# A change to a kernel

A Trainium2 kernel in Tile for eight cores. Each change is traced through the code before it is run; then its result is given, and at the end why.

## The inputs

From the reference program:

~~~python
kernel_name = 'mk_seq_postln_d1_jaxref_r2_810fc7'
_drawn_inputs = setup_float32
def setup_float32(seed: int=0):
    np.random.seed(seed)
    _w = jnp.asarray
    def _L0_attn_setup():
        import jax, jax.numpy as jnp
        import numpy as np
        NUM_HEADS = 16
        key = jax.random.key(0)
        kx, kq, kk, kv = jax.random.split(key, 4)
        N, S, D = (2, 2048, 512)
        scale = 1.0 / np.sqrt(D)
        x = jax.random.normal(kx, (N, S, D), dtype=jnp.float32)
        Wq = jax.random.normal(kq, (D, D), dtype=jnp.float32) * scale
        Wk = jax.random.normal(kk, (D, D), dtype=jnp.float32) * scale
        Wv = jax.random.normal(kv, (D, D), dtype=jnp.float32) * scale
        return {'x': x, 'Wq': Wq, 'Wk': Wk, 'Wv': Wv}
    _L0_attn_in = _L0_attn_setup()
    def _L0_ffn_setup():
        import jax, jax.numpy as jnp
        import numpy as np
        MAX_VAL = 100.0
        key = jax.random.key(0)
        k1, k2, k3 = jax.random.split(key, 3)
        B, S, D_IN, D_OUT = (4, 4096, 512, 512)
        x = jax.random.normal(k1, (B, S, D_IN), dtype=jnp.float32)
        weights = jax.random.normal(k2, (D_OUT, D_IN), dtype=jnp.float32)
        scale = jnp.ones((D_OUT,), dtype=jnp.float32)
        bias = jax.random.normal(k3, (D_OUT,), dtype=jnp.float32)
        return {'x': x, 'weights': weights, 'scale': scale, 'bias': bias}
    _L0_ffn_in = _L0_ffn_setup()
    _d = {'L0_attn_x': _L0_attn_in['x'], 'L0_attn_Wq': _L0_attn_in['Wq'], 'L0_attn_Wk': _L0_attn_in['Wk'], 'L0_attn_Wv': _L0_attn_in['Wv'], 'L0_ffn_weights': _L0_ffn_in['weights'], 'L0_ffn_scale': _L0_ffn_in['scale'], 'L0_ffn_bias': _L0_ffn_in['bias']}
    _x0 = _d['L0_attn_x']
    _d['L0_attn_x'] = jax.random.normal(jax.random.fold_in(jax.random.key(0), 1), (4, 2048, 512), dtype=_x0.dtype)
    del _x0
    return _d
def setup_float32(seed=0):
    import zlib
    import numpy as np
    out = dict(_drawn_inputs(seed))
    spreads = {'L0_ffn_scale': (1.0, 0.2)}
    factors = {}
    for name, (base, spread) in spreads.items():
        noise = np.random.default_rng([zlib.crc32(name.encode()), seed]).standard_normal(out[name].shape)
        drawn = base * np.exp(spread * noise) if base else spread * noise
        out[name] = jnp.asarray(drawn.astype(out[name].dtype))
    for name, factor in factors.items():
        out[name] = (out[name] * factor).astype(out[name].dtype)
    return out
def setup_inputs():
    return {k: jnp.asarray(v).astype(jnp.bfloat16) for k, v in setup_float32(0).items()}
~~~

## The kernel

This version passes the check below.

~~~python
from concourse import mybir, bass
from concourse.libnrt import PhysicalAddress, get_dma_mask_from_physical, logical_to_physical_core_id
N_CORES = 8
BLOCKS = [(0, 0, 512), (0, 512, 256), (0, 768, 256), (1, 0, 256), (1, 256, 256), (1, 512, 256),
          (2, 0, 256), (2, 256, 256), (3, 0, 256), (3, 256, 256), (2, 512, 256), (3, 512, 256),
          (1, 768, 256), (2, 768, 256), (3, 768, 128), (3, 896, 128)]
RING = 24
SW = 15
def input_shard_spec():
    return {}
def kernel(tc, ins, outs):
    nc = tc.nc
    bf = mybir.dt.bfloat16
    f32 = mybir.dt.float32
    ACT = mybir.ActivationFunctionType
    ALU = mybir.AluOpType
    ET = mybir.EngineType
    PSUM = bass.MemoryType.PSUM
    x = ins["L0_attn_x"]
    Wq, Wk, Wv = ins["L0_attn_Wq"], ins["L0_attn_Wk"], ins["L0_attn_Wv"]
    Wf, fs, fb = ins["L0_ffn_weights"], ins["L0_ffn_scale"], ins["L0_ffn_bias"]
    out = outs[0]
    out_rows = out[:, :, :].rearrange("n s d -> (n s) d").rearrange("(r t p) d -> t p r d", r=8, p=128)
    of = out[:, :, :].rearrange("n s d -> (n s) d")
    scale = 1.0 / (32.0 ** 0.5)
    xf = x[:, :, :].rearrange("n s d -> (n s) d")
    pid = nc.sync.partition_id()
    own = nc.sync.snap(pid * 1024)
    oth = nc.sync.snap((pid // 2) * 2048 + ((pid + 1) % 2) * 1024)
    import contextlib
    with contextlib.ExitStack() as es:
        ces = es.enter_context(contextlib.ExitStack())
        const = es.enter_context(tc.tile_pool(name="const", bufs=1))
        work = es.enter_context(tc.tile_pool(name="work", bufs=3))
        psA = es.enter_context(tc.tile_pool(name="psA", bufs=1, space=PSUM))
        p1s = contextlib.ExitStack()
        psB = {"w": 2}
        psO = es.enter_context(tc.tile_pool(name="psO", bufs=1, space=PSUM))
        psB["p"] = p1s.enter_context(tc.tile_pool(name="psB1", bufs=1, space=PSUM))
        Wqk = const.tile([128, 8, 512], bf, name="Wqk")
        WqT, WkT = Wqk[:, 0:4, :], Wqk[:, 4:8, :]
        WvT = const.tile([128, 4, 512], bf, name="WvT")
        WfT = const.tile([128, 4, 512], bf, name="WfT")
        xTs = [const.tile([128, 8, 512], bf, name=f"xT{j}") for j in range(2)]
        xT = [xTs[j // 2][:, 4 * (j % 2):4 * (j % 2) + 4, :] for j in range(4)]
        KT = const.tile([128, 4, 2048], bf, name="KT")
        QT = const.tile([128, 4, 1024], bf, name="QT")
        V = const.tile([128, 16, 512], bf, name="V")
        ring = const.tile([128, RING, 512], bf, name="ring")
        xr = const.tile([128, 8, 512], bf, name="xr")
        w0 = [ring[:, 16 + i, :] for i in range(3)]
        scb = const.tile([128, 512], bf, name="scb")
        brow = const.tile([128, 512], bf, name="brow")
        orow = const.tile([128, 128], bf, name="orow")
        ident = const.tile([128, 128], bf, name="ident")
        sel = const.tile([128, 4], bf, name="sel")
        ones = const.tile([128, 32], bf, name="ones")
        rall = const.tile([128, 128], f32, name="rall")
        mhalf = const.tile([128, 4], f32, name="mhalf")
        epst = const.tile([128, 1], f32, name="epst")
        nc.scalar.preload_act_table_set("natural_log_exp_and_others")
        nc.sync.dma_start(out=w0[0], in_=Wk[0:128, :])
        nc.sync.dma_start(out=w0[1], in_=Wq[0:128, :])
        nc.sync.dma_start(out=xr[:, 0:4, :], in_=xf[bass.ds(own, 512), :].rearrange("(t p) d -> p t d", p=128))
        nc.sync.dma_start(out=w0[2], in_=Wv[0:128, :])
        def load_wT(dst, src, r0, r1):
            for c in range(4):
                nc.sync.dma_start_transpose(dst[:, c, r0:r1], src[r0:r1, c * 128:(c + 1) * 128])
        def load_xT(ck):
            base = own if ck < 2 else oth
            for c in range(4):
                nc.sync.dma_start_transpose(xT[ck][:, c, :],
                                            xf[bass.ds(base + (ck % 2) * 512, 512), c * 128:(c + 1) * 128])
        load_xT(1)
        load_xT(2)
        load_xT(3)
        load_wT(WqT, Wq, 128, 512)
        load_wT(WkT, Wk, 128, 512)
        load_wT(WvT, Wv, 128, 512)
        load_wT(WfT, Wf, 0, 512)
        nc.sync.dma_start(out=xr[:, 4:8, :], in_=xf[bass.ds(own + 512, 512), :].rearrange("(t p) d -> p t d", p=128))
        warm = const.tile([128, 256], bf, name="warm")
        nc.vector.memset(warm[:], 0.0)
        nc.gpsimd.memset(ident[:], 0.0)
        nc.gpsimd.affine_select(out=ident[:], in_=ident[:], compare_op=ALU.not_equal, fill=1.0,
                                base=0, pattern=[[-1, 128]], channel_multiplier=1)
        nc.vector.memset(ones[:], 1.0)
        nc.vector.memset(mhalf[:], -0.5)
        nc.vector.memset(epst[:], 1e-5)
        nc.gpsimd.memset(sel[:], 0.0)
        nc.gpsimd.affine_select(out=sel[:], in_=sel[:], compare_op=ALU.not_equal, fill=1.0,
                                base=0, pattern=[[-32, 4]], channel_multiplier=1)
        nc.vector.memset(brow[:], 0.0)
        nc.vector.memset(orow[:], 0.0)
        nc.vector.memset(orow[0:1, :], 1.0)
        nc.gpsimd.dma_start(out=brow[0:1, :], in_=fb[:].rearrange("(a d) -> a d", a=1))
        nc.gpsimd.dma_start(out=scb[:], in_=fs[:].rearrange("(a d) -> a d", a=1).to_broadcast([128, 512]))
        late = []
        def later(fn):
            late.append(fn)
        def run_late():
            while late:
                late.pop(0)()
        late2 = []
        def later2(fn):
            late2.append(fn)
        def run_late2():
            run_late()
            while late2:
                late2.pop(0)()
        def misc(shape=(128, 512)):
            run_late()
            return psO.tile(list(shape), f32, name="misc", tag="misc")
        def proj_K(g, ck, ps=None):
            p = ps if ps is not None else misc()
            for c in range(4):
                nc.tensor.matmul(p[:, :], lhsT=WkT[:, c, g * 128:(g + 1) * 128], rhs=xT[ck][:, c, :],
                                 start=(c == 0), stop=(c == 3))
            later(lambda: nc.vector.tensor_copy(KT[:, g, ck * 512:(ck + 1) * 512], p[:, :]))
        def proj_Q(g, j, act=False, ps=None):
            p = ps if ps is not None else misc()
            for c in range(4):
                nc.tensor.matmul(p[:, :], lhsT=WqT[:, c, g * 128:(g + 1) * 128], rhs=xT[j][:, c, :],
                                 start=(c == 0), stop=(c == 3))
            if act:
                nc.scalar.copy(QT[:, g, j * 512:(j + 1) * 512], p[:, :])
            else:
                later(lambda: nc.vector.tensor_copy(QT[:, g, j * 512:(j + 1) * 512], p[:, :]))
        def proj_V(g, ck):
            p = misc((128, 4, 128))
            for i in range(4):
                for c in range(4):
                    nc.tensor.matmul(p[:, i, :], lhsT=xT[ck][:, c, i * 128:(i + 1) * 128],
                                     rhs=WvT[:, c, g * 128:(g + 1) * 128],
                                     start=(c == 0), stop=(c == 3), skip_group_check=True)
            later(lambda: nc.vector.tensor_copy(V[:, ck * 4:(ck + 1) * 4, g * 128:(g + 1) * 128], p[:]))
        def prep_ffn(c):
            t = work.tile([128, 512], bf, name="wsgn", tag="wsgn")
            nc.vector.tensor_scalar(t[:], WfT[:, c, :], scalar1=0.0, scalar2=2.0, op0=ALU.is_ge, op1=ALU.mult)
            nc.vector.scalar_tensor_tensor(WfT[:, c, :], t[:], -1.0, scb[:], op0=ALU.add, op1=ALU.mult)
        units = []
        ustart = []
        for bi, (g, q0, qn) in enumerate(BLOCKS):
            m = 512 // qn
            ustart.append(len(units))
            for kg in range(16 // m):
                for h in range(4):
                    units.append((bi, g, kg, h, q0, qn, m))
        ustart.append(len(units))
        n_units = len(units)
        chunks = []
        s = 0
        while s < n_units:
            for sz in (3, 2 if len(chunks) < 2 * SW else 3):
                e = min(s + sz, n_units)
                chunks.append((s, e))
                s = e
        uit = {}
        for ci, (a, b) in enumerate(chunks):
            for u in range(a, b):
                uit[u] = ci // 2
        S_tiles = {}
        pvt = {}
        def emit_S(ci):
            s, e = chunks[ci]
            if s == e:
                return
            t = bank(ci % 2)
            S_tiles[ci] = t
            mm = max(units[u][6] for u in range(s, e))
            for k in range(mm):
                for u in range(s, e):
                    bi, g, kg, h, q0, qn, m = units[u]
                    if k >= m:
                        continue
                    kt = kg * m + k
                    nc.tensor.matmul(t[:, u - s, k * qn:(k + 1) * qn],
                                     lhsT=KT[32 * h:32 * h + 32, g, kt * 128:(kt + 1) * 128],
                                     rhs=QT[32 * h:32 * h + 32, g, q0:q0 + qn],
                                     start=True, stop=True, skip_group_check=True)
        def emit_exp(ci):
            s, e = chunks[ci]
            t = S_tiles.pop(ci, None)
            a = s
            while a < e:
                b = min(e, (a // RING + 1) * RING)
                nc.scalar.activation(ring[:, a % RING:a % RING + (b - a), :], t[:, a - s:b - s, :], ACT.Exp, scale=scale)
                a = b
        def emit_PV(s, e):
            for u in range(s, e):
                bi, g, kg, h, q0, qn, m = units[u]
                if kg == 0 and h == 0:
                    acc = psO.tile([128, 512], f32, name="acc", tag="acc")
                    if qn == 512:
                        pvt[bi] = (acc[:, :], psB["p"].tile([128, 512], f32, name="sm", tag="sm")[:, :])
                    else:
                        pvt[bi] = (acc[:, 0:256], acc[:, 256:512])
            mm = max(units[u][6] for u in range(s, e))
            for k in range(mm):
                for u in range(s, e):
                    bi, g, kg, h, q0, qn, m = units[u]
                    if k >= m:
                        continue
                    kt = kg * m + k
                    pv = pvt[bi][0]
                    nc.tensor.matmul(pv[32 * h:32 * h + 32, 0:qn],
                                     lhsT=V[:, kt, g * 128 + h * 32:g * 128 + h * 32 + 32],
                                     rhs=ring[:, u % RING, k * qn:(k + 1) * qn],
                                     start=(kt == 0), stop=(kt == 15), skip_group_check=True)
        def emit_add(o):
            bi, g, kg, h, q0, qn, m = units[o * 8]
            r0 = (o * 8) % RING
            if o * 8 + 8 == n_units:
                return None
            pa = work.tile([128, 2048], bf, name="pa", tag="pa", bufs=2)
            if m == 1:
                nc.vector.tensor_tensor(pa[:].rearrange("p (a b) -> p a b", a=4), ring[:, r0:r0 + 4, :],
                                        ring[:, r0 + 4:r0 + 8, :], op=ALU.add)
            else:
                nc.vector.tensor_tensor(pa[:].rearrange("p (a b) -> p a b", a=8), ring[:, r0:r0 + 8, 0:256],
                                        ring[:, r0:r0 + 8, 256:512], op=ALU.add)
            return pa
        def emit_sum(o, pa):
            bi, g, kg, h, q0, qn, m = units[o * 8]
            sm = pvt[bi][1]
            n_o = (16 // m) * 4 // 8
            oo = o - ustart[bi] // 8
            if pa is None:
                todo = []
                for a in range(2):
                    for k in range(m):
                        todo.append([ring[:, (o * 8 + a * 4 + hh) % RING, k * qn:(k + 1) * qn] for hh in range(4)])
            elif m == 1:
                todo = [[pa[:, hh * 512:(hh + 1) * 512] for hh in range(4)]]
            else:
                parts = 256 // qn
                todo = []
                for a in range(2):
                    for k in range(parts):
                        todo.append([pa[:, (a * 4 + hh) * 256 + k * qn:(a * 4 + hh) * 256 + (k + 1) * qn] for hh in range(4)])
            for i, row in enumerate(todo):
                for hh in range(4):
                    nc.tensor.matmul(sm[32 * hh:32 * hh + 32, 0:qn], lhsT=ones[:], rhs=row[hh],
                                     start=(qn == 512 and oo == 0 and i == 0),
                                     stop=(oo == n_o - 1 and i == len(todo) - 1),
                                     skip_group_check=True)
        def group_evac(bi, g, q0, qn, act=False):
            pv, sm = pvt.pop(bi)
            aT = work.tile([128, 512], bf, name="aT", tag="aT", bufs=2)
            sT = work.tile([128, 512], bf, name="sT", tag="sT", bufs=2)
            nc.vector.tensor_scalar(sT[:, 0:qn], sm[:, 0:qn], scalar1=1e38, scalar2=None, op0=ALU.min)
            if act:
                nc.scalar.copy(aT[:, 0:qn], pv[:, 0:qn])
            else:
                nc.vector.tensor_copy(aT[:, 0:qn], pv[:, 0:qn])
            return aT, sT
        def rows_sum(bi, qn, sT, p):
            nt = qn // 128
            for t in range(nt):
                nc.tensor.matmul(p[:, t * 4:t * 4 + 4], lhsT=sT[:, t * 128:(t + 1) * 128], rhs=sel[:], start=True, stop=True,
                                 skip_group_check=True)
            rc0 = sum(b[2] // 32 for b in BLOCKS[:bi])
            rc = rall[:, rc0:rc0 + nt * 4].rearrange("p (t h) -> p t h", t=nt)
            later(lambda: nc.vector.reciprocal(rc, p[:, 0:nt * 4].rearrange("p (t h) -> p t h", t=nt)))
            return rc
        def rows_val(bi, g, q0, qn, aT, rc, p):
            nt = qn // 128
            for t in range(nt):
                nc.tensor.matmul(p[:, t * 128:(t + 1) * 128], lhsT=aT[:, t * 128:(t + 1) * 128], rhs=ident[:], start=True,
                                 stop=True, skip_group_check=True)
            t0 = q0 // 128
            def fin():
                an = work.tile([128, 4, 128], f32, name="an", tag="an", bufs=2)
                nc.vector.tensor_tensor(an[:, 0:nt, :].rearrange("p t (h e) -> p t h e", h=4),
                                        p[:, 0:nt * 128].rearrange("p (t h e) -> p t h e", t=nt, h=4),
                                        rc.unsqueeze(3).to_broadcast([128, nt, 4, 32]), op=ALU.mult)
                eng = nc.vector if bi == len(BLOCKS) - 1 else nc.gpsimd
                eng.tensor_tensor(out=xr[:, t0:t0 + nt, g * 128:(g + 1) * 128], in0=an[:, 0:nt, :],
                                  in1=xr[:, t0:t0 + nt, g * 128:(g + 1) * 128], op=ALU.add)
            later(fin)
        def ln_stats(src, tag, act=False):
            nt = len(src)
            mv = work.tile([128, 4, 2], f32, name="mv" + tag, tag="mv" + tag)
            for t in range(nt):
                st = work.tile([128, 6], f32, name="st", tag="st")
                nc.vector.bn_stats(st[:], src[t])
                nc.vector.bn_aggr(mv[:, t, :], st[:])
            rs = work.tile([128, 4], f32, name="rs" + tag, tag="rs" + tag)
            if act:
                lv = work.tile([128, 4], f32, name="lv" + tag, tag="lv" + tag)
                nc.scalar.activation(lv[:, 0:nt], mv[:, 0:nt, 1], ACT.Ln, bias=epst[:, 0:1])
                nc.scalar.activation(rs[:, 0:nt], lv[:, 0:nt], ACT.Exp, scale=-0.5)
                return mv, rs
            nc.gpsimd.tensor_scalar(rs[:, 0:nt], mv[:, 0:nt, 1], scalar1=1e-5, scalar2=None, op0=ALU.add)
            nc.gpsimd.tensor_tensor(out=rs[:, 0:nt], in0=rs[:, 0:nt], in1=mhalf[:, 0:nt], op=ALU.pow)
            return mv, rs
        def ln_apply(dst, src, mv, rs, t, eng):
            eng.tensor_scalar(dst, src, scalar1=mv[:, t, 0:1], scalar2=rs[:, t:t + 1],
                                    op0=ALU.subtract, op1=ALU.mult)
        evs = [xTs[0], xTs[1], Wqk] + [const.tile([128, 8, 514 if t == 4 else 512], bf, name=f"ev{t}") for t in range(5)]
        for e in evs[3:]:
            nc.gpsimd.memset(e[:], 0.0)
        evs = [evs[3], evs[4], evs[5], evs[6], evs[0], evs[1], evs[2], evs[7]]
        hb = {}
        hT = {}
        h2 = {}
        l1 = {}
        l2 = {}
        def ln1_stats(t, act=False):
            l1[t] = ln_stats([xr[:, t, :]], "a", act)
        def ln1_apply(t, eng):
            hb[t] = work.tile([128, 512], bf, name="hb", tag="hb", bufs=4)
            ln_apply(hb[t][:], xr[:, t, :], *l1.pop(t), 0, eng)
        def h_tr(t, alloc=misc, act=False):
            p = alloc((128, 4, 128))
            for c in range(4):
                nc.tensor.matmul(p[:, c, :], lhsT=hb[t][:, c * 128:(c + 1) * 128], rhs=ident[:], start=True, stop=True,
                                 skip_group_check=True)
            hT[t] = work.tile([128, 4, 128], bf, name="hT", tag="hT", bufs=2)
            if act:
                nc.scalar.copy(hT[t][:], p[:, :, :])
            else:
                later(lambda: nc.vector.tensor_copy(hT[t][:], p[:, :, :]))
        def ffn(t, alloc=misc, eng=None):
            p = alloc((128, 512))
            nc.tensor.matmul(p[:, :], lhsT=orow[:], rhs=brow[:], start=True, stop=False)
            for c in range(4):
                nc.tensor.matmul(p[:, :], lhsT=hT[t][:, c, :], rhs=WfT[:, c, :], start=False, stop=(c == 3))
            def fin():
                y = work.tile([128, 512], f32, name="y", tag="y", bufs=2)
                nc.vector.tensor_scalar(y[:], p[:, :], scalar1=100.0, scalar2=-100.0, op0=ALU.min, op1=ALU.max)
                h2[t] = work.tile([128, 512], f32, name="h2", tag="h2", bufs=3)
                (eng or nc.gpsimd).tensor_tensor(out=h2[t][:], in0=y[:], in1=hb[t][:], op=ALU.add)
            later(fin)
        def ln2_stats(t, act=False):
            l2[t] = ln_stats([h2[t][:]], "b", act)
        ccs = {}
        guard = {}
        def open_cc():
            cm = tc.collective(replica_groups=[list(range(8))], shared_outs=[e[:] for e in evs], sems=8)
            ccs["cc"] = ces.enter_context(cm)
        def check_range():
            fo = work.tile([128, 514], bf, name="fo7", tag="fo7", bufs=1)
            mx = work.tile([128, 2], f32, name="mx", tag="mx", bufs=1)
            nc.vector.tensor_reduce(mx[:, 0:1], rall[:], axis=mybir.AxisListType.X, op=ALU.max)
            nc.vector.tensor_reduce(mx[:, 1:2], rall[:], axis=mybir.AxisListType.X, op=ALU.min)
            nc.vector.tensor_scalar(mx[:, 1:2], mx[:, 1:2], scalar1=1e-30, scalar2=None, op0=ALU.is_lt)
            nc.vector.scalar_tensor_tensor(fo[:, 512:513], mx[:, 0:1], 1e20, mx[:, 1:2], op0=ALU.is_gt, op1=ALU.max)
            nc.vector.tensor_copy(fo[:, 513:514], fo[:, 512:513])
            guard["fo"] = fo
        def send(t, eng):
            cc = ccs["cc"]
            last = t == 7
            fo = guard["fo"] if last else work.tile([128, 512], bf, name="fo", tag="fo", bufs=3)
            ln_apply(fo[:, 0:512], h2[t][:], *l2.pop(t), 0, eng)
            for arm in tc.SwitchCoreId([ET.Pool]):
                rank = arm.logical % 8
                home = arm.logical - rank
                phys = [logical_to_physical_core_id(home + r, arm.node_id_4, trn_type="TRN2") for r in range(8)]
                masks = [get_dma_mask_from_physical(p, phys[0]) for p in phys]
                pa = PhysicalAddress.from_phys(phys[0], node_id=arm.node_id_4)
                cc.remote_dma(evs[t][:, rank, :], fo[:], remote_sem=cc.sems[t], pid=pa.pnc, routing_id=pa.rid,
                              dma_engine_mask=masks[rank])
                if rank == 0:
                    cc.wait_inc(cc.sems[t], sum(bin(m).count("1") for m in masks), acquire=[evs[t][:]])
            nc.sync.dma_start(out=out_rows[t], in_=evs[t][:, :, 0:512])
        fill = []
        chains = []
        STAGES = [
            (0, 1, lambda t: later2(lambda: ln1_stats(t))),
            (0, 2, lambda t: later2(lambda: ln1_apply(t, nc.vector))),
            (2, 1, lambda t: h_tr(t)),
            (1, 2, lambda t: ffn(t)),
            (0, 1, lambda t: later2(lambda: ln2_stats(t))),
            (0, 1, lambda t: later2(lambda: send(t, nc.vector))),
        ]
        def at(it, fn, kind=1):
            fill.append((it, len(fill), fn, kind))
        def run_fill(it, slot):
            fill.sort(key=lambda z: (z[0], z[1]))
            free = [1]
            def ok(kind):
                if kind == 0:
                    return slot == 1
                if free[0] and (slot == 1 or kind == 2):
                    free[0] = 0
                    return True
                return False
            todo, keep = [], []
            for f in fill:
                (todo if f[0] <= it and ok(f[3]) else keep).append(f)
            fill[:] = keep
            for f in todo:
                f[2]()
            for ch in list(chains):
                due, t, k = ch
                kind, gap, fn = STAGES[k]
                if due > it or not ok(kind):
                    continue
                fn(t)
                ch[0], ch[2] = it + gap, k + 1
                if ch[2] == len(STAGES):
                    chains.remove(ch)
        def bank(i):
            if i == 0:
                return psA.tile([128, 3, 512], f32, name="SA", tag="SA")
            return psB["p"].tile([128, psB["w"], 512], f32, name="SB", tag="SB")
        with tc.manual_schedule(engines={ET.PE, ET.Activation, ET.DVE}):
            def po(tag):
                return psO.tile([128, 512], f32, name=tag, tag=tag)
            def sm1():
                return psB["p"].tile([128, 512], f32, name="sm", tag="sm")
            wm = po("misc")
            for i in range(22):
                nc.tensor.matmul(wm[:, 0:256], lhsT=warm[:, 0:128], rhs=warm[:, 0:256], start=True, stop=True,
                                 skip_group_check=True)
            def tr4(ps, srcs):
                for i, sr in enumerate(srcs):
                    nc.tensor.matmul(ps[:, i * 128:(i + 1) * 128], lhsT=sr, rhs=ident[:],
                                     start=True, stop=True, skip_group_check=True)
            def as4(ps):
                return ps.rearrange("p (c d) -> p c d", c=4)
            p = po("acc")
            tr4(p, [w0[0][:, c * 128:(c + 1) * 128] for c in range(4)])
            nc.vector.tensor_copy(WkT[:, :, 0:128], as4(p[:]))
            p = sm1()
            tr4(p, [w0[1][:, c * 128:(c + 1) * 128] for c in range(4)])
            nc.scalar.copy(WqT[:, :, 0:128], as4(p[:]))
            spots = [bank(0)[:, 0, :], bank(1)[:, 0, :], po("misc"), po("acc")]
            for c in range(4):
                tr4(spots[c], [xr[:, t, c * 128:(c + 1) * 128] for t in range(4)])
                if c % 2 == 0:
                    nc.vector.tensor_copy(xT[0][:, c, :], spots[c][:, :])
                else:
                    nc.scalar.copy(xT[0][:, c, :], spots[c][:, :])
            proj_K(0, 0, ps=sm1())
            run_late()
            proj_Q(0, 0, act=True, ps=bank(1)[:, 0, :])
            def wv0():
                m0 = misc()
                tr4(m0, [w0[2][:, c * 128:(c + 1) * 128] for c in range(4)])
                nc.vector.tensor_copy(WvT[:, :, 0:128], as4(m0[:]))
            at(0, lambda: (wv0(), proj_V(0, 0)))
            for i, fn in enumerate([lambda: proj_K(0, 1), lambda: proj_V(0, 1), lambda: proj_K(0, 2),
                                    lambda: proj_V(0, 2), lambda: proj_K(0, 3), lambda: proj_V(0, 3),
                                    lambda: proj_Q(0, 1)]):
                at([1, 3, 4, 6, 7, 9, 11][i], fn)
            first = {1: 3, 2: 6, 3: 8}
            second = {1: 5, 2: 10, 3: 11}
            it_cc = uit[ustart[10]] + 2
            order = []
            for g in range(1, 4):
                u0 = ustart[first[g]]
                order.append((uit[u0] - 3, lambda g=g: proj_Q(g, 0)))
                order.append((min(uit[ustart[second[g]]] - 3, it_cc - 4), lambda g=g: proj_Q(g, 1)))
                for ck in range(4):
                    order.append((uit[u0 + 8 * ck] - 2.5, lambda g=g, ck=ck: proj_K(g, ck)))
                    order.append((uit[u0 + 8 * ck] - 0.5, lambda g=g, ck=ck: proj_V(g, ck)))
            order.sort(key=lambda z: z[0])
            slot = 10.0 ** 9
            for dl, fn in reversed(order):
                slot = min(slot - 1.1, dl)
                at(int(slot), fn)
            for c in range(4):
                at(uit[ustart[8]] + 2 * c, lambda c=c: later2(lambda: prep_ffn(c)), 0)
            at(it_cc, open_cc, 0)
            def tail(st):
                g, q0, qn = BLOCKS[-1]
                cnt = [0]
                def alloc(shape):
                    cnt[0] += 1
                    tg = ["acc", "SA", "misc", "SB"][cnt[0] % 4]
                    if tg == "SA":
                        p = bank(0)[:, 0, :]
                    elif tg == "SB":
                        p = bank(1)[:, 0, :]
                    else:
                        p = po(tg)
                    if len(shape) == 3:
                        n = shape[1] * shape[2]
                        return p[:, 0:n].rearrange("p (a b) -> p a b", a=shape[1])
                    return p
                bi = len(BLOCKS) - 1
                run_late2()
                rc = rows_sum(bi, qn, st["s"], alloc((128, 512)))
                run_late()
                rows_val(bi, g, q0, qn, st["a"], rc, alloc((128, 512)))
                run_late()
                steps = [lambda t: ln1_stats(t, True), lambda t: ln1_apply(t, nc.vector),
                         lambda t: h_tr(t, alloc, True), lambda t: ffn(t, alloc, nc.vector),
                         lambda t: ln2_stats(t, True), lambda t: send(t, nc.vector)]
                act = [(ch[1], ch[2]) for ch in chains] + [(q0 // 128, 0)]
                while act:
                    nxt = []
                    for t, k in act:
                        steps[k](t)
                        run_late()
                        if k + 1 < len(steps):
                            nxt.append((t, k + 1))
                    act = nxt
                    if "fo" not in guard:
                        check_range()
            n_it = (len(chunks) + 1) // 2
            next_pv = 0
            gi = 0
            pas = []
            it = 0
            while gi < len(BLOCKS) or fill:
                if 2 * it < len(chunks):
                    emit_S(2 * it)
                    emit_exp(2 * it)
                run_fill(it, 1)
                if 2 * it + 1 < len(chunks):
                    emit_S(2 * it + 1)
                    emit_exp(2 * it + 1)
                if it > 0 and gi < len(BLOCKS):
                    for o in pas:
                        emit_sum(*o)
                    pas = []
                    if next_pv == ustart[gi + 1]:
                        g, q0, qn = BLOCKS[gi]
                        st = {}
                        run_late()
                        st["a"], st["s"] = group_evac(gi, g, q0, qn, act=gi == len(BLOCKS) - 1)
                        def r1(bi=gi, g=g, q0=q0, qn=qn, st=st):
                            st["r"] = rows_sum(bi, qn, st["s"], misc())
                        def r2(bi=gi, g=g, q0=q0, qn=qn, st=st):
                            rows_val(bi, g, q0, qn, st["a"], st["r"], misc())
                        def r12(bi=gi, g=g, q0=q0, qn=qn, st=st):
                            p = misc()
                            rc = rows_sum(bi, qn, st["s"], p[:, 256:512])
                            rows_val(bi, g, q0, qn, st["a"], rc, p[:, 0:256])
                        if gi == len(BLOCKS) - 1:
                            gi += 1
                            tail(st)
                            break
                        if gi == 0:
                            p1s.close()
                            psB["p"] = es.enter_context(tc.tile_pool(name="psB2", bufs=1, space=PSUM))
                            psB["w"] = 3
                            assert it == SW - 1
                            at(it + 1, r1, 2)
                            at(it + 2, r2, 2)
                        else:
                            at(it + 1, r12, 2)
                        if g == 3:
                            t0, nt = q0 // 128, qn // 128
                            for t in range(nt):
                                chains.append([it + 3 + 3 * t, t0 + t, 0])
                        gi += 1
                    else:
                        avail = chunks[min(2 * it - 1, len(chunks) - 1)][1]
                        e = min(avail // 4 * 4, ustart[gi + 1])
                        if e > next_pv:
                            emit_PV(next_pv, e)
                        for o in range(next_pv // 8, e // 8):
                            pas.append((o, emit_add(o)))
                        next_pv = e
                run_fill(it, 2)
                run_late2()
                it += 1
        ces.close()
        i32 = mybir.dt.int32
        fl = work.tile([128, 1], bf, name="fl", tag="fl", bufs=1)
        nc.vector.tensor_reduce(fl[:], evs[7][:, :, 512:513].rearrange("p r f -> p (r f)"),
                                axis=mybir.AxisListType.X, op=ALU.max)
        pf = psO.tile([128, 512], f32, name="misc", tag="misc")
        nc.tensor.matmul(pf[0:1, 0:1], lhsT=fl[:], rhs=ones[:, 0:1], start=True, stop=True)
        fi = work.tile([1, 1], i32, name="fi", tag="fi", bufs=1)
        nc.vector.tensor_scalar(fi[:], pf[0:1, 0:1], scalar1=1.0, scalar2=None, op0=ALU.min)
        flag = nc.values_load(fi[0:1, 0:1], min_val=0, max_val=1)
        with tc.If(flag > 0):
            def ps(tag):
                if tag in ("SA", "SB"):
                    return bank(0 if tag == "SA" else 1)
                return psO.tile([128, 512], f32, name=tag, tag=tag)
            def tr4(p, srcs):
                for i, sr in enumerate(srcs):
                    nc.tensor.matmul(p[:, i * 128:(i + 1) * 128], lhsT=sr, rhs=ident[:], start=True, stop=True,
                                     skip_group_check=True)
            nat = evs[1][:, 4:8, :]
            fT = [evs[0][:, 0:4, :], evs[0][:, 4:8, :], evs[1][:, 0:4, :]]
            for W, dst in zip((Wq, Wk, Wv), fT):
                nc.sync.dma_start(out=nat, in_=W[:, :].rearrange("(t p) d -> p t d", p=128))
                for c in range(4):
                    p = ps("misc")
                    tr4(p, [nat[:, t, c * 128:(c + 1) * 128] for t in range(4)])
                    nc.vector.tensor_copy(dst[:, c, :], p[:])
            with tc.For_i(0, 4, 1) as b:
                for hf in range(2):
                    nc.sync.dma_start(out=evs[2 + hf][:], in_=xf[bass.ds(b * 2048 + hf * 1024, 1024), :].rearrange("(t p) d -> p t d", p=128))
                for ck in range(4):
                    for c in range(4):
                        p = ps("misc")
                        tr4(p, [evs[2 + ck // 2][:, 4 * (ck % 2) + t, c * 128:(c + 1) * 128] for t in range(4)])
                        nc.vector.tensor_copy(xT[ck][:, c, :], p[:])
                for ck in range(4):
                    for g in range(4):
                        p = ps("misc")
                        for c in range(4):
                            nc.tensor.matmul(p[:], lhsT=fT[1][:, c, g * 128:(g + 1) * 128], rhs=xT[ck][:, c, :],
                                             start=(c == 0), stop=(c == 3))
                        nc.vector.tensor_copy(KT[:, g, ck * 512:(ck + 1) * 512], p[:])
                        p = ps("misc")
                        for c in range(4):
                            nc.tensor.matmul(p[:], lhsT=xT[ck][:, c, g * 128:(g + 1) * 128], rhs=fT[2][:, c, :],
                                             start=(c == 0), stop=(c == 3))
                        nc.vector.tensor_copy(V[:, 4 * ck + g, :], p[:])
                for hf in range(2):
                    for j in range(2):
                        for g in range(4):
                            p = ps("misc")
                            for c in range(4):
                                nc.tensor.matmul(p[:], lhsT=fT[0][:, c, g * 128:(g + 1) * 128],
                                                 rhs=xT[2 * hf + j][:, c, :], start=(c == 0), stop=(c == 3))
                            nc.vector.tensor_copy(QT[:, g, j * 512:(j + 1) * 512], p[:])
                    with tc.For_i(0, 8, 1) as i:
                        qc = work.tile([128, 4, 128], bf, name="aT", tag="aT", bufs=2)
                        nc.vector.tensor_copy(qc[:], QT[:, :, bass.ds(i * 128, 128)])
                        rows = work.tile([128, 512], f32, name="y", tag="y", bufs=2)
                        for h in range(16):
                            g, r = h // 4, 32 * (h % 4)
                            sa, sb = ps("SA"), ps("SB")
                            for ck in range(4):
                                nc.tensor.matmul((sa[:, ck, :] if ck < 3 else sb[:, 0, :]),
                                                 lhsT=qc[r:r + 32, g, :], rhs=KT[r:r + 32, g, ck * 512:(ck + 1) * 512],
                                                 start=True, stop=True, skip_group_check=True)
                            m3 = work.tile([128, 4], f32, name="m3", tag="rsa")
                            nc.vector.tensor_reduce(m3[:, 0:1], sa[:].rearrange("p a b -> p (a b)"),
                                                    axis=mybir.AxisListType.X, op=ALU.max)
                            nc.vector.tensor_reduce(m3[:, 1:2], sb[:, 0, :], axis=mybir.AxisListType.X, op=ALU.max)
                            nc.vector.tensor_tensor(out=m3[:, 2:3], in0=m3[:, 0:1], in1=m3[:, 1:2], op=ALU.max)
                            nc.vector.tensor_scalar(m3[:, 3:4], m3[:, 2:3], scalar1=-scale, scalar2=None, op0=ALU.mult)
                            pe = work.tile([128, 2048], bf, name="pa", tag="pa", bufs=2)
                            nc.scalar.activation(pe[:, 0:1536], sa[:].rearrange("p a b -> p (a b)"), ACT.Exp,
                                                 scale=scale, bias=m3[:, 3:4])
                            nc.scalar.activation(pe[:, 1536:2048], sb[:, 0, :], ACT.Exp, scale=scale, bias=m3[:, 3:4])
                            sm2 = work.tile([128, 2], f32, name="sm2", tag="lvb")
                            nc.vector.tensor_reduce(sm2[:, 0:1], pe[:], axis=mybir.AxisListType.X, op=ALU.add)
                            nc.vector.reciprocal(sm2[:, 1:2], sm2[:, 0:1])
                            o = ps("acc")
                            for k4 in range(4):
                                p = ps("misc")
                                tr4(p, [pe[:, (4 * k4 + k) * 128:(4 * k4 + k + 1) * 128] for k in range(4)])
                                pT = work.tile([128, 512], bf, name="sT", tag="sT", bufs=2)
                                nc.vector.tensor_copy(pT[:], p[:])
                                for k in range(4):
                                    nc.tensor.matmul(o[:, 0:32], lhsT=pT[:, k * 128:(k + 1) * 128],
                                                     rhs=V[:, 4 * k4 + k, h * 32:(h + 1) * 32],
                                                     start=(k4 == 0 and k == 0), stop=(k4 == 3 and k == 3))
                            nc.vector.tensor_scalar(rows[:, h * 32:(h + 1) * 32], o[:, 0:32], scalar1=sm2[:, 1:2],
                                                    scalar2=None, op0=ALU.mult)
                        hp = work.tile([128, 512], f32, name="h2", tag="h2", bufs=3)
                        nc.vector.tensor_tensor(out=hp[:], in0=rows[:],
                                                in1=evs[2 + hf][:, bass.ds(i, 1), :].rearrange("p a d -> p (a d)"), op=ALU.add)
                        hbf = work.tile([128, 512], bf, name="hb", tag="hb", bufs=4)
                        ln_apply(hbf[:], hp[:], *ln_stats([hp[:]], "a", True), 0, nc.vector)
                        p = ps("misc")
                        tr4(p, [hbf[:, c * 128:(c + 1) * 128] for c in range(4)])
                        hTf = work.tile([128, 512], bf, name="hT", tag="hT", bufs=2)
                        nc.vector.tensor_copy(hTf[:], p[:])
                        p = ps("misc")
                        nc.tensor.matmul(p[:], lhsT=orow[:], rhs=brow[:], start=True, stop=False)
                        for c in range(4):
                            nc.tensor.matmul(p[:], lhsT=hTf[:, c * 128:(c + 1) * 128], rhs=WfT[:, c, :], start=False,
                                             stop=(c == 3))
                        yy = work.tile([128, 512], f32, name="y", tag="y", bufs=2)
                        nc.vector.tensor_scalar(yy[:], p[:], scalar1=100.0, scalar2=-100.0, op0=ALU.min, op1=ALU.max)
                        hq = work.tile([128, 512], f32, name="h2", tag="h2", bufs=3)
                        nc.vector.tensor_tensor(out=hq[:], in0=yy[:], in1=hbf[:], op=ALU.add)
                        ff = work.tile([128, 512], bf, name="fo", tag="fo", bufs=3)
                        ln_apply(ff[:], hq[:], *ln_stats([hq[:]], "b", True), 0, nc.vector)
                        nc.sync.dma_start(out=of[bass.ds(b * 2048 + hf * 1024 + i * 128, 128), :], in_=ff[:])
~~~

## The check

Each version is built for the chip and then run in the instruction-level simulator with its race detector on. The run must end, and the outputs must be finite and agree with the reference within bounds. A version can fail by a data race, a semaphore race, a deadlock, NaN or inf, wrong values, a read of memory that it has not written, or a refusal by the build. The simulator fills memory that was never written with NaN and refuses most reads of bytes that still belong to an earlier tile. Tile gives a tile its slot at its first write; tiles of one tag take their slots in the order in which the code first writes them, while other ready work may be reordered; a deadlock over slots is found when the kernel is built. The race detector takes semaphore waits and drains, with what follows from them, as order. Queue order serves between TensorE's matmuls and transposes, except in the row-tile case below; on another engine it does not order a compute instruction's write after an earlier compute instruction's read, whatever the distance. It also counts as data races, when nothing orders them, two engines on one PSUM bank and 32-partition quadrant, reads included; two matmuls from different row tiles of one tiling mode into one bank and quadrant; and two Pool instructions in which different Q7 cores both read or both write the same 16 partitions, the cores being counted from each operand's start partition. A wait on an engine's compute instruction covers its earlier compute instructions. Most reads of SBUF or PSUM bytes last written under another tensor's name are refused, padding included.

## Change 1, to the kernel above

~~~diff
--- before.py
+++ after.py
@@ -411,7 +411,7 @@
             def sm1():
                 return psB["p"].tile([128, 512], f32, name="sm", tag="sm")
             wm = po("misc")
-            for i in range(22):
+            for i in range(14):
                 nc.tensor.matmul(wm[:, 0:256], lhsT=warm[:, 0:128], rhs=warm[:, 0:256], start=True, stop=True,
                                  skip_group_check=True)
             def tr4(ps, srcs):
@@ -440,8 +440,8 @@
                 m0 = misc()
                 tr4(m0, [w0[2][:, c * 128:(c + 1) * 128] for c in range(4)])
                 nc.vector.tensor_copy(WvT[:, :, 0:128], as4(m0[:]))
-            at(0, lambda: (wv0(), proj_V(0, 0)))
-            for i, fn in enumerate([lambda: proj_K(0, 1), lambda: proj_V(0, 1), lambda: proj_K(0, 2),
+            at(0, lambda: (wv0(), proj_K(0, 1)))
+            for i, fn in enumerate([lambda: proj_V(0, 0), lambda: proj_V(0, 1), lambda: proj_K(0, 2),
                                     lambda: proj_V(0, 2), lambda: proj_K(0, 3), lambda: proj_V(0, 3),
                                     lambda: proj_Q(0, 1)]):
                 at([1, 3, 4, 6, 7, 9, 11][i], fn)
@@ -509,10 +509,13 @@
                 if 2 * it < len(chunks):
                     emit_S(2 * it)
                     emit_exp(2 * it)
-                run_fill(it, 1)
+                if it > 0:
+                    run_fill(it, 1)
                 if 2 * it + 1 < len(chunks):
                     emit_S(2 * it + 1)
                     emit_exp(2 * it + 1)
+                if it == 0:
+                    run_fill(it, 1)
                 if it > 0 and gi < len(BLOCKS):
                     for o in pas:
                         emit_sum(*o)
~~~

### Trace

1. The diff, in order.
 - Hunk 1: warm-up matmuls into `wm` (tag `misc`, columns 0:256) fall from 22 to 14.
 - Hunk 2: `proj_K(0, 1)` moves from fill time 1 to fill time 0, beside `wv0()`. `proj_V(0, 0)` moves from fill time 0 to fill time 1. KT, V, WvT and tag `misc` are touched.
 - Hunk 3: at `it == 0`, `run_fill(it, 1)` runs after `emit_S(1)`/`emit_exp(1)` instead of between the two chunks. Other iterations keep their place.

2. Warm-up. Does anything read `wm`? No line does: each matmul is `start=True, stop=True` on zeros in `warm`. The `misc` slot is next taken by `spots[2]`, a TensorE write queued behind these. The count only changes clock warmth.

3. Hunk 3 and the S chunks. Does `emit_S(1)` need something from the fill at `it == 0`? Sizes are 3 then 2 while `len(chunks) < 30`, so iteration i covers units 5i to 5i+4. Block 0 has m = 1 and kt = u // 4. Chunk 1 holds units 3 and 4, so kt 0 and 1, in KT columns 0:256. `proj_K(0, 0, ps=sm1())` followed by `run_late()` wrote columns 0:512, and `proj_Q(0, 0, act=True, ...)` wrote QT. Nothing from the fill is wanted.
 The `SB` slot held the proj_Q result; `nc.scalar.copy` reads it at once, so `bank(1)` is free after that copy.

4. K deadlines. Columns 512:1024 of KT are first needed at unit 16, in chunk 6 (units 15, 16, 17), iteration 3. `proj_K(0, 1)` now sits in iteration 0, and its copy is issued by `run_late2()` at that iteration's end. Unit 32 falls in iteration 6 against `proj_K(0, 2)` at 4; unit 48 in iteration 9 against `proj_K(0, 3)` at 7. All come early enough.

5. Inside the new time-0 fill. `wv0()` takes `misc`, transposes Wv rows and copies to WvT columns 0:128 directly. `proj_K` then takes `misc` again, whose slot frees when that copy is done. The copy needs only earlier PE work, so no cycle forms. xT[1] comes from `load_xT(1)`.

6. V deadlines. Is V for kt 0..3 written before the first PV? At `it == 1`:
 - `emit_S(2)`, `emit_exp(2)`.
 - `run_fill(1, 1)`: one kind-1 item is allowed (`free[0] = 0` after it), and the earliest is `proj_V(0, 0)`. It calls `misc()`, which runs `run_late()` while the list is empty, emits 16 matmuls, and ends with `later(lambda: nc.vector.tensor_copy(V[:, ck * 4:...` The copy is only appended to `late`.
 - `emit_S(3)`, `emit_exp(3)`: they call `bank`, not `misc`, so `late` is not drained.
 - `it > 0`: `pas` is empty; `next_pv` = 0 against `ustart[1]` = 64, so the else branch runs. `avail = chunks[1][1]` = 5, and `e = min(5 // 4 * 4, 64)` = 4 > 0, so `emit_PV(0, 4)` runs.
 - `emit_PV` takes `acc` by `psO.tile` directly and issues four matmuls with `lhsT=V[:, 0, h * 32:...]`.
 - Only then come `run_fill(1, 2)` and `run_late2()`, which finally emits the copy into V.

7. Does another line write V earlier, or drain `late` between? V is `const.tile([128, 16, 512], ...)`, with no memset. Its writers before the fallback branch are the copies in `proj_V`, and this is the first one. `chains` is empty at iteration 1, and no kind-2 item is due. So the read precedes every write of V in the code. Dependencies follow the traced order, so the later copy becomes a write after this read rather than its producer. In the earlier arrangement `proj_V(0, 0)` ran at iteration 0, where `it > 0` skips PV and `run_late2()` emitted the copy first.

8. The other V deadlines. `proj_V(0, 1)` at iteration 3 has its copy at that iteration's end; kt 4 (unit 16) is first read at iteration 4, where avail = 20. At iteration 3 avail is 15 and e = 12, so kt 2 is the highest read. That place is sound.

9. Weighing. One fault stands and is certain on every schedule: four PV matmuls of iteration 1 are issued against V[:, 0, 0:128] before anything has written that tile. If a value were fetched it would be NaN fill, but the read of a never-written tile is met first. A slot cycle is less likely, since the copy itself waits only on earlier PE work. The forecast is a read of unwritten memory.

Verdict before the run: it reads memory that it has not written, or goes out of bounds (chance of passing: 3 in 100).

### Result

The version read memory that it had not written, or went out of bounds.

~~~text
concourse.bass_interp.WorkerFailure: Worker process crashed during simulation: 1 (exit code 1), 2 (exit code 1), 3 (exit code 1), 4 (exit code 1), 5 (exit code 1), 6 (exit code 1), 7 (exit code 1), 8 (exit code 1)
Worker 1 raised RuntimeError: Attempt to read data for sbuf tensor V_118 (id: 13) accessed memory that's uninitialized
(The other workers' errors are in this exception's `raised`, and on stderr.)
~~~

## Trying a fix

Steps 6 and 7 found this fault: the unwritten "sbuf tensor V_118" is `V`, read by `emit_PV(0, 4)` in iteration 1. The repair must emit the deferred copy of `proj_V(0, 0)` before that call; draining `late` inside the fill keeps the change's new places.

~~~diff
--- before.py
+++ after.py
@@ -442,5 +442,5 @@
                 nc.vector.tensor_copy(WvT[:, :, 0:128], as4(m0[:]))
             at(0, lambda: (wv0(), proj_K(0, 1)))
-            for i, fn in enumerate([lambda: proj_V(0, 0), lambda: proj_V(0, 1), lambda: proj_K(0, 2),
+            for i, fn in enumerate([lambda: (proj_V(0, 0), run_late()), lambda: proj_V(0, 1), lambda: proj_K(0, 2),
                                     lambda: proj_V(0, 2), lambda: proj_K(0, 3), lambda: proj_V(0, 3),
                                     lambda: proj_Q(0, 1)]):
~~~

The copy into V[:, 0:4, 0:128] is now traced in `run_fill(1, 1)`, ahead of `emit_PV(0, 4)`, so the matmuls depend on it. It waits only for TensorE work queued earlier, so no cycle forms; WvT is written in iteration 0. Later V and KT copies still precede their readers, and slots and bank counts stay the same. The remaining risk is a hidden fault in the moved fill, which looks small. Chance of passing: 94 in 100.

The patched version passed the check.

The pass confirms that the copy traced inside the time-1 fill cures the fault. It keeps all three hunks, though none was tested alone, and the patched version was not run on a chip. What it gives up is slack: the first PV matmuls now wait, in the same iteration, for a copy of a projection issued just before `emit_S(3)`. A `run_late()` directly before `emit_PV(next_pv, e)` would be another place; it was not run.

## Why change 1 failed

The rule comes from the code: `emit_PV` may only be issued after the copy that fills the V rows it reads, since dependencies follow the traced order. Before the change, time 0 protected these lines: PV is skipped in iteration 0, and its closing `run_late2()` emitted the copy. A chip would be harmed, though this was not run: kt 0's product would take whatever SBUF held.

The trace in hindsight. Steps 6 and 7 decided it, and the recount agrees with them. Step 8 tests only `proj_V(0, 1)`; the remaining two also come in time, at iterations 6 and 9 against first reads at 8 and 11. The patched version keeps the new fill order, the shorter warm-up and the moved iteration-0 fill, so its pass settles the doubts closed in steps 2 to 5 for this check. The trace named no second fault, and the patched run showed none.

To carry over. When a change moves a producer to a later trip of a hand-ordered loop, find the line that actually emits its deferred write, and compare that place with the first consumer's in the traced order, within the trip as well as between trips.
